# A change to a kernel

A Trainium2 kernel in raw Bass. Each change is traced through the code before it is run; then its result is given, and at the end why.

## The inputs

From the reference program:

~~~python
kernel_name = 'mk_vit_tower_postln_d1_tok_img768_r4_54e686'
~~~

The reference program's inputs, by name, type and shape:

~~~text
x: float32 [8, 3, 128, 128]
L0_tok_w_patch: float32 [768, 192]
L0_tok_b_patch: float32 [192]
L0_tok_g1: float32 [192]
L0_tok_beta1: float32 [192]
L0_tok_w_qkv: float32 [192, 2304]
L0_tok_w_out: float32 [768, 192]
L0_tok_b_out: float32 [192]
L0_tok_g2: float32 [192]
L0_tok_beta2: float32 [192]
L0_tok_w_ff1: float32 [192, 768]
L0_tok_b_ff1: float32 [768]
L0_tok_w_ff2: float32 [768, 192]
L0_tok_b_ff2: float32 [192]
L0_attn_w_qkv: float32 [192, 576]
L0_attn_b_qkv: float32 [576]
L0_attn_w_proj: float32 [192, 192]
L0_attn_b_proj: float32 [192]
L0_ffn_g1: float32 [192]
L0_ffn_b1: float32 [192]
L0_ffn_g2: float32 [192]
L0_ffn_b2: float32 [192]
L0_ffn_Wr: float32 [192]
L0_ffn_br: float32 []
L0_ffn_Wq: float32 [192, 192]
L0_ffn_bq: float32 [192]
L0_ffn_Wk: float32 [192, 192]
L0_ffn_bk: float32 [192]
L0_ffn_Wv: float32 [192, 192]
L0_ffn_bv: float32 [192]
L0_ffn_Wo: float32 [192, 192]
L0_ffn_bo: float32 [192]
L0_ffn_Wm: float32 [192, 192]
L0_ffn_bm: float32 [192]
L0_ffn_W1: float32 [192, 768]
L0_ffn_bf1: float32 [768]
L0_ffn_W2: float32 [768, 192]
L0_ffn_bf2: float32 [192]
~~~

## The kernel

This version passes the check below. Parts that the changes do not touch are left out, as marked.

~~~python
import concourse.bass as bass
import numpy as np
from concourse import mybir
from contextlib import ExitStack
IMAGES, CHANNELS, SIDE, PATCH = 8, 3, 128, 16
GRID = SIDE // PATCH
TOKENS = GRID * GRID
ALL = IMAGES * TOKENS
TILE = 128
PER_TILE = TILE // TOKENS
TILES = ALL // TILE
DIM = 192
HALF = DIM // 2
PATCH_DIM = CHANNELS * PATCH * PATCH
PATCH_CHUNKS = PATCH_DIM // 128
HEADS = 12
HEAD1 = 64
INNER = HEADS * HEAD1
INNER_CHUNKS = INNER // 128
HEAD = DIM // HEADS
CHUNK_HEADS = HEADS // 2
PAD = 32
MLP = 768
MLP_CHUNKS = MLP // 128
PICKED = max(1, int(round(0.15 * TOKENS)))
ALL_PICKED = IMAGES * PICKED
HEAD_ROWS = 64
# ... lines 28 to 34 stand in the diff
    at = 0
    for n, width in CONSTS.items():
        if n == name:
            return at, at + width
        at += width
    return 0, at
def vit_kernel(nc, A, out):
# ... lines 42 to 44 left out
    with ctx:
        (PATCHES, QKV, ATTEND, OUT, FF, QUANT, SCORES2, ATTEND2, PROJ, ROUTE, ATTEND3, FF3, END) = range(13)
        ALWAYS = (PATCHES, END)
        floor, ceiling = (nc.sbuf_base + 31) // 32 * 32, nc.sbuf_top
        placed = []
        def sb(name, shape, life, dtype=f32):
            width = int(np.prod(shape[1:])) * (2 if dtype == bf16 else 4)
            width = (width + 31) // 32 * 32
            at = floor
            for start, end, first, last in sorted(placed):
                if first <= life[1] and life[0] <= last and start < at + width and at < end:
                    at = end
            assert at + width <= ceiling, (name, at + width, ceiling)
            placed.append((at, at + width, *life))
            return nc.alloc_sbuf_tensor_at(name, shape, dtype, offset=at)
        def sem(name):
            return ctx.enter_context(nc.semaphore(name))
        stats = sb("stats", [128, TILES, 6], ALWAYS)
# ... lines 63 to 68 stand in the diff
        gm = sb("gm", [128, 3], ALWAYS)
        mx1, sum1, inv1, mx2, sum2, inv2, f2 = (sb(n, [128, TILES, HEADS], ALWAYS) for n in
                                                ("mx1", "sum1", "inv1", "mx2", "sum2", "inv2", "f2"))
        mx3, sum3, inv3 = (sb(n, [128, IMAGES], ALWAYS) for n in ("mx3", "sum3", "inv3"))
        wmax, wscale, winv = (sb(n, [128, 2], ALWAYS) for n in ("wmax", "wscale", "winv"))
        hmax = sb("hmax", [128, TILES + 1], ALWAYS)
        hs = sb("hs", [128, 3], ALWAYS)
# ... lines 76 to 79 left out
        ps_ = sb("ps_", [128, 2], ALWAYS)
# ... lines 81 to 83 left out
        (eneg, eneg1, score, less, tie, total, total_e, total_i, rank, rest, weight) = (
            sb(n, [128, TILES], ALWAYS) for n in
            ("eneg", "eneg1", "score", "less", "tie", "total", "total_e", "total_i", "rank", "rest", "weight"))
        ident = sb("ident", [128, 128], ALWAYS)
        ident_b = sb("ident_b", [128, 128], (PATCHES, ATTEND2), bf16)
        consts = sb("consts", [128, const_at("")[1]], (PATCHES, ATTEND3))
# ... lines 90 to 100 stand in the diff
        w_qkv2 = sb("w_qkv2", [HALF, 2, 3 * DIM], (PATCHES, OUT))
        w_proj = sb("w_proj", [128, 3, DIM], (PATCHES, OUT))
        w_qkv = sb("w_qkv", [HALF, 2, 3 * INNER], (PATCHES, ATTEND))
        xT = sb("xT", [128, TILES, PATCH_CHUNKS, TILE], (PATCHES, PATCHES))
# ... lines 105 to 108 left out
        def row(name):
            return rows[:, ROWS.index(name), :]
        def col(name, chunk):
            return cols[:, COLS.index(name), chunk:chunk + 1]
        same, before = const("same"), const("before")
        pick_at = const("pick").rearrange("p (t n) -> p t n", t=TILES)
        head_mask = const("head")[0:HALF, :]
        xhat = sb("xhat", [128, TILES, DIM], ALWAYS)
        t1 = sb("t1", [128, TILES, DIM], (PATCHES, OUT))
        t1b = sb("t1b", [128, TILES, DIM], (QKV, OUT))
        hT = sb("hT", [HALF, 2, ALL], (QKV, ATTEND))
# ... lines 120 to 124 left out
        t2 = sb("t2", [128, TILES, DIM], (OUT, FF))
        t2b = sb("t2b", [128, TILES, DIM], (OUT, FF))
        h2T = sb("h2T", [HALF, 2, ALL], (OUT, FF))
        ff = sb("ff", [128, MLP_CHUNKS, ALL], (FF, FF))
        h1 = sb("h1", [128, TILES, DIM], (FF, PROJ))
        h1b = sb("h1b", [128, TILES, DIM], (QUANT, PROJ))
# ... lines 131 to 136 left out
        qk2 = sb("qk2", [HALF, 4, ALL], (QUANT, SCORES2))
        v2 = sb("v2", [128, TILES, DIM], (QUANT, ATTEND2))
# ... lines 139 to 144 left out
        q3h = sb("q3h", [HALF, 2, IMAGES, HEAD_ROWS], (QUANT, ATTEND3))
        e2 = sb("e2", [128, TILES, CHUNK_HEADS, PER_TILE, TOKENS], (SCORES2, ATTEND2))
        p2 = sb("p2", [128, TILES, CHUNK_HEADS, PER_TILE * TOKENS], (ATTEND2, ATTEND2))
        p2q = sb("p2q", [128, TILES, CHUNK_HEADS, PER_TILE * TOKENS], (ATTEND2, ATTEND2), bf16)
        pT2 = sb("pT2", [128, TILES, CHUNK_HEADS, 128], (ATTEND2, ATTEND2), bf16)
        o_r = sb("o_r", [128, 3, TILES, PER_TILE, TOKENS], (ATTEND2, PROJ))
        o_q = sb("o_q", [128, 3, TILES, PER_TILE, TOKENS], (ATTEND2, PROJ), bf16)
        zpre = sb("zpre", [128, TILES, DIM], (PROJ, PROJ))
        z = sb("z", [128, TILES, DIM], (PROJ, END))
        zb = sb("zb", [128, TILES, DIM], (PROJ, END))
        nh = sb("nh", [128, TILES, DIM], (PROJ, ROUTE))
        ng = sb("ng", [128, TILES, DIM], (PROJ, ROUTE))
        n3 = sb("n3", [128, TILES, DIM], (PROJ, ATTEND3))
        nT = sb("nT", [HALF, 2, ALL], (PROJ, ATTEND3))
        score_b = sb("score_b", [128, TILES, 128], (ROUTE, ROUTE))
# ... lines 160 to 162 left out
        mixer = sb("mixer", [128, TILES, 128], (ROUTE, ATTEND3))
        picked = sb("picked", [128, TILES, ALL_PICKED], (ROUTE, ATTEND3))
        pickedT = sb("pickedT", [ALL_PICKED, ALL], (ROUTE, ATTEND3))
        mixT = sb("mixT", [HALF, 2, ALL], (ROUTE, ATTEND3))
# ... lines 167 to 173 stand in the diff
        o3T = sb("o3T", [HALF, 2, PER_TILE, TILES, PICKED], (ATTEND3, ATTEND3))
        a3 = sb("a3", [ALL_PICKED, DIM], (ATTEND3, ATTEND3))
        mixb = sb("mixb", [128, TILES, DIM], (ATTEND3, ATTEND3))
        mixz = sb("mixz", [128, TILES, DIM], (ATTEND3, ATTEND3))
        h4 = sb("h4", [128, TILES, DIM], (ATTEND3, END))
        h4z = sb("h4z", [128, TILES, DIM], (ATTEND3, END))
        h5T = sb("h5T", [HALF, 2, ALL], (FF3, END))
        ff3 = sb("ff3", [128, MLP_CHUNKS, ALL], (FF3, END))
        ypre = sb("ypre", [128, TILES, DIM], (END, END))
        y = sb("y", [128, TILES, DIM], (END, END))
        pairs = [ctx.enter_context(nc.psum_tensor(f"pair{i}", [128, 2, 512], f32)) for i in range(4)]
        def bank(i):
            return pairs[i // 2][:, i % 2, :]
        def split_chunks(ap):
            return ap[0:HALF, 0:2 * TILE].rearrange("p (c n) -> p c n", c=2)
        def tokens(t):
# ... lines 190 to 195 stand in the diff
        ld_x = [sem(f"ld_x{t}") for t in range(TILES)]
        ld_x0 = [sem(f"ld_x0_{g}") for g in range(3)]
        ld_wp = [sem(f"ld_wp{g}") for g in range(3)]
        ld = {n: sem("ld_" + n) for n in ("ident", "const", "rows", "rows_tok", "row0", "cols", "cols_ff", "w_qk", "w_v", "w_out", "w_ff1", "w_ff2",
# ... lines 200 to 217 stand in the diff
        OUT_BANK = [6, 7, 4, 5]
        block = ctx.enter_context(nc.Block())
        @block.sync
        def _(sp):
            third = PATCH_CHUNKS // 3
            for g in range(3):
                cc = slice(g * third, (g + 1) * third)
                sp.dma_start(w_patch[:, cc], A["w_patch"][:, cc]).then_inc(ld_wp[g], 16)
                sp.dma_start(xT[:, 0, cc], A["xT"][:, 0, cc]).then_inc(ld_x0[g], 16)
# ... lines 227 to 230 left out
            for m in range(2):
                half = slice(m * INNER, (m + 1) * INNER)
                sp.dma_start(w_qkv[:, :, half], A["w_qkv"][:, :, half]).then_inc(ld["w_qk"], 16)
            sp.dma_start(w_qkv[:, :, 2 * INNER:3 * INNER], A["w_qkv"][:, :, 2 * INNER:3 * INNER]).then_inc(ld["w_v"], 16)
            sp.dma_start(w_qkv2[:], A["w_qkv2"]).then_inc(ld["w_qkv2"], 16)
            sp.wait_ge(mk["zero"], 1)
            for r in range(4):
                sp.dma_start(w_proj[PAD * r:PAD * r + HEAD], A["w_proj"][r]).then_inc(ld["w_proj"], 16)
            sp.dma_start(consts[:], A["consts"]).then_inc(ld["const"], 16)
            sp.dma_start(cols_ff[:], A["cols_ff"]).then_inc(ld["cols_ff"], 16)
            sp.dma_start(rows[:, 1:3], A["rows"][1:3].rearrange("(a r) n -> a r n", a=1)
                         .to_broadcast([128, 2, DIM])).then_inc(ld["rows_tok"], 16)
            sp.dma_start(w_out[:], A["w_out"]).then_inc(ld["w_out"], 16)
            sp.dma_start(w_ff1[:], A["w_ff1"]).then_inc(ld["w_ff1"], 16)
# ... lines 245 to 251 stand in the diff
            sp.dma_start(W2[:], A["W2"]).then_inc(ld["W2"], 16)
            for t in range(TILES):
                sp.wait_ge(mk["y"], t + 1)
                sp.dma_start(out[tokens(t), :], y[:, t]).then_inc(stored, 16)
            sp.wait_ge(stored, 16 * TILES)
        @block.tensor
        def _(te):
            mm = nc.tensor.matmul
            def turn(dst, src, parts):
                return nc.tensor.transpose(dst, src, ident[0:parts, 0:parts])
            def turn_tile(src, t, where):
                for c in range(2):
                    last = turn(bank(where)[0:HALF, c * TILE:(c + 1) * TILE],
                                src[:, t, c * HALF:(c + 1) * HALF], 128)
                return last
# ... lines 267 to 295 left out
            def scores(t):
# ... lines 297 to 299 left out
                for h2 in range(INNER_CHUNKS):
                    for i in range(PER_TILE):
                        for r in range(2):
                            where, half, slot = place1(2 * h2 + r)
# ... lines 304 to 342 left out
            def attend(t):
                te.wait_ge(mk["v"], t + 1)
                te.wait_ge(mk["pT"], t + 1)
                for h2 in range(INNER_CHUNKS):
                    for r in range(2):
                        where, half, slot = place1(2 * h2 + r)
# ... lines 349 to 371 left out
            te.wait_ge(ld["w_out"], 16)
# ... lines 373 to 375 left out
            turn_p(3)
            project_out(1)
            attend(3)
# ... lines 379 to 387 stand in the diff
                        last = mm(bank(4 + n % 4)[:, 0:256], w[:, c, m * 128:(m + 1) * 128],
                                  src[:, c, half * 256:(half + 1) * 256], start=(c == 0), stop=(c == 1))
                    last.then_inc(done, 1)
            def down(t, w, src, done):
                for c in range(MLP_CHUNKS):
                    last = mm(bank(t)[:, 0:DIM], src[:, c, tokens(t)], w[:, c, :],
                              start=(c == 0), stop=(c == MLP_CHUNKS - 1))
                last.then_inc(done, 1)
# ... lines 396 to 409 stand in the diff
            te.wait_ge(mk["gelu"], 2 * MLP_CHUNKS)
            turn_spread(MAX_H, 4)
            for t in range(TILES):
                te.wait_ge(mk["hr"], t + 1)
                turn_tile(hr, t, t).then_inc(pe["hT"], 1)
            te.wait_ge(mk["wq"], 2)
            te.wait_ge(mk["hq"], 4)
            te.wait_ge(mk["scale"], 2)
# ... lines 418 to 444 left out
            def turn_p2(t):
                te.wait_ge(mk["p2"], t + 1)
                dst = bank(t).bitcast(bf16)
# ... lines 448 to 450 left out
            def attend2(t):
                te.wait_ge(mk["pT2"], t + 1)
                for h in range(HEADS):
                    for i in range(PER_TILE):
                        ii = slice(64 * i, 64 * i + 64)
                        half, slot = h // CHUNK_HEADS, h % CHUNK_HEADS
# ... lines 457 to 470 left out
            te.wait_ge(mk["pT2"], 4)
            turn_spread(MAX_O, 0)
            for t in range(TILES):
                te.wait_ge(mk["oq"], t // 2 + 1)
                for c in range(3):
                    last = mm(bank(t)[:, 0:DIM], o_q[:, c, t].rearrange("p i n -> p (i n)"), wproj_q[:, c, :],
# ... lines 477 to 510 stand in the diff
                last = turn(bank(0)[0:ALL_PICKED, tokens(t)], picked[:, t, :], 128)
            last.then_inc(pe["pickT"], 1)
            te.wait_ge(mk["nselT"], 1)
            for m in range(2):
                for c in range(2):
                    last = mm(bank(1)[0:HALF, m * ALL_PICKED:(m + 1) * ALL_PICKED],
                              w_ffn[:, WQ, c, m * HALF:(m + 1) * HALF], nselT[:, c, :],
# ... lines 518 to 529 stand in the diff
                for c in range(2):
# ... lines 531 to 536 stand in the diff
                    last = mm(bank(4 + t)[:, 0:DIM], mixT[:, c, tokens(t)], w_ffn[:, WM, c, :],
                              start=(c == 0), stop=(c == 1))
                last.then_inc(pe["mix"], 1)
            te.wait_ge(mk["p3"], 1)
            for t in range(TILES):
                last = turn(bank(2)[:, tokens(t)], p3[:, 2 * t:2 * t + 2, :].rearrange("p i j -> p (i j)"), 128)
            last.then_inc(pe["pT3"], 1)
            te.wait_ge(mk["pickT"], 1)
            te.wait_ge(mk["pT3"], 1)
# ... lines 546 to 553 left out
            te.wait_ge(mk["sub3"], 1)
            te.wait_ge(mk["o3T"], 2)
# ... lines 556 to 558 left out
            last.then_inc(pe["a3"], 1)
            te.wait_ge(mk["a3"], 1)
            for t in range(TILES):
                te.wait_ge(mk["mixz"], t + 1)
# ... lines 563 to 576 stand in the diff
        @block.gpsimd
        def _(pool):
            steps = [0]
            def step(ins):
                steps[0] += 1
                ins.then_inc(pool_step, 1)
                pool.wait_ge(pool_step, steps[0])
            def inverse_deviation(group):
                tt = GROUPS[group]
                pool.wait_ge(mk["var"], group + 1)
                nc.gpsimd.tensor_tensor(rstd[:, tt[0]:tt[-1] + 1], var_eps[:, tt[0]:tt[-1] + 1],
                                        power[:, 0:len(tt)], ALU.pow).then_inc(mk["rstd"], 1)
# ... lines 589 to 593 left out
            pool.wait_ge(ld["ident"], 16)
# ... lines 595 to 597 left out
            pool.wait_ge(ld["rows_tok"], 16)
            for t in range(TILES):
                nc.gpsimd.tensor_tensor(t1b[:, t], t1[:, t], row("b_out"), ALU.add).then_inc(mk["t1b"], 1)
            pool.wait_ge(mk["wscale"], 1)
            step(nc.gpsimd.tensor_scalar(wqkv_r[:], w_qkv2[:], winv[0:HALF, 0:1], ROUND, ALU.mult, ALU.add))
            nc.gpsimd.tensor_scalar(wqkv_q[:], wqkv_r[:], -ROUND, None, ALU.add).then_inc(mk["wq"], 1)
# ... lines 604 to 609 stand in the diff
                    nc.gpsimd.tensor_tensor(t2b[:, t], t2[:, t], row("b_ff2"), ALU.add).then_inc(mk["t2b"], 1)
            for t in range(TILES):
                pool.wait_ge(mk["h1"], t + 1)
                nc.gpsimd.tensor_tensor(h1b[:, t], h1[:, t], row("b_proj"), ALU.add).then_inc(mk["h1b"], 1)
            step(nc.gpsimd.memset(v_q[:], 0.0))
            step(nc.gpsimd.memset(q3h[:], 0.0))
            pool.wait_ge(mk["scale"], 3)
# ... lines 617 to 629 stand in the diff
                for t in (2 * g, 2 * g + 1):
                    pool.wait_ge(mk["zb"], t + 1)
                    nc.gpsimd.tensor_tensor(h4z[:, t], h4[:, t], zb[:, t], ALU.add).then_inc(mk["h4z"], 1)
# ... lines 633 to 635 left out
        def _(act):
            act.dma_start(rows[:, 0:1], A["rows"][0:1].rearrange("(a r) n -> a r n", a=1)
                          .to_broadcast([128, 1, DIM])).then_inc(ld["row0"], 16)
            act.dma_start(cols[:], A["cols"]).then_inc(ld["cols"], 16)
            def from_chunks(t, where, dst, scale, bias, done):
                for c in range(2):
                    last = nc.scalar.activation(dst[:, c, tokens(t)], split_chunks(bank(where))[:, c, :], ACT.Identity,
                                                scale=col(scale, c), bias=col(bias, c))
                last.then_inc(done, 1)
# ... lines 645 to 661 left out
            def keep_o(t):
                act.wait_ge(pe["o"], t + 1)
                nc.scalar.activation(oT1[:, :, t].rearrange("p c i n -> p i c n"),
                                     pairs[t % 2][:, :, 0:384].rearrange("p i (c n) -> p i c n", n=TOKENS),
                                     ACT.Copy).then_inc(mk["oT"], 1)
# ... lines 667 to 671 left out
            keep_pT(0)
            exp1(3)
            for t in range(TILES):
# ... lines 675 to 692 stand in the diff
                                     bias=-ROUND).then_inc(mk["hq"], 1)
            act.wait_ge(mk["scale"], 2)
            for m in range(4):
                act.wait_ge(pe["qk2"], m + 1)
                nc.scalar.activation(qk2[:, m, :], bank(4 + m)[0:HALF, :], ACT.Identity, scale=hs[0:HALF, 2:3],
                                     bias=col("bq2" if m < 2 else "bk2", m % 2)).then_inc(mk["qk2"], 1)
            act.wait_ge(mk["scale"], 3)
            nc.scalar.activation(qk_r[:, 0:2], qk2[:, 0:2], ACT.Identity, scale=qinv[0:HALF, 0:1],
                                 bias=round_bias[0:HALF, 0:1]).then_inc(mk["qkr"], 1)
# ... lines 702 to 704 left out
            for t in range(TILES):
                act.wait_ge(mk["sub2"], t + 1)
                nc.scalar.activation(e2[:, t], e2[:, t], ACT.Exp, scale=slog[:, 0:1]).then_inc(mk["exp2"], 1)
            for t in range(TILES):
                act.wait_ge(pe["pT2"], t + 1)
                nc.scalar.activation(pT2[:, t].rearrange("p h n -> p (h n)"), bank(t).bitcast(bf16)[:, 0:768],
                                     ACT.Copy).then_inc(mk["pT2"], 1)
            act.wait_ge(mk["scale"], 4)
            for g in range(2):
                nc.scalar.activation(o_r[:, :, 2 * g:2 * g + 2, 1, :].rearrange("p c t n -> p t c n"),
                                     pairs[3][:, g, 0:384].rearrange("p (t c n) -> p t c n", t=2, c=3),
                                     ACT.Identity, scale=os_[:, 4:5], bias=round_bias[:, 0:1]).then_inc(mk["or"], 1)
# ... lines 717 to 729 stand in the diff
            act.wait_ge(mk["sub3"], 1)
# ... lines 731 to 741 stand in the diff
            steps = [0]
            def step(ins):
                steps[0] += 1
                ins.then_inc(dve_step, 1)
                dve.wait_ge(dve_step, steps[0])
            def wide(ap, n):
                return ap.unsqueeze(len(ap.shape)).to_broadcast(list(ap.shape) + [n])
            def statistics(group, src):
                tt = GROUPS[group]
                for t in tt:
                    last = v.bn_stats(stats[:, t], src[:, t])
                step(last)
                for t in tt:
# ... lines 755 to 768 stand in the diff
                    dve.wait_ge(pe["wide"], nth)
                v.tensor_copy(spread[:, 0:width, :], wide(maxima, 128)).then_inc(mk["spread"], 1)
                dve.wait_ge(pe["wide"], nth + 1)
# ... lines 772 to 774 left out
            dve.wait_ge(ld["row0"], 16)
            for t in range(TILES):
                dve.wait_ge(pe["patch"], t + 1)
                v.tensor_tensor(t1[:, t], bank(t)[:, 0:DIM], row("b_patch"), ALU.add).then_inc(mk["t1"], 1)
# ... lines 779 to 789 left out
            def soft_scores(t):
                src = pairs[2 + t % 2][:, :, 0:384].rearrange("p r (s j) -> p r s j", j=TOKENS)
# ... lines 792 to 820 left out
                    v.tensor_tensor(t2[:, t], bank(OUT_BANK[t])[:, 0:DIM], t1b[:, t], ALU.add).then_inc(mk["t2"], 1)
# ... lines 822 to 837 left out
            v.tensor_tensor(hs[:, 2:3], hs[:, 0:1], wscale[:, 0:1], ALU.mult).then_inc(mk["scale"], 2)
# ... lines 839 to 841 left out
                v.scalar_tensor_tensor(out=v2[:, t], in0=bank(t)[:, 0:DIM], scalar=hs[:, 2:3], in1=row("bv2"),
                                       op0=ALU.mult, op1=ALU.add).then_inc(mk["v2"], 1)
# ... lines 844 to 862 left out
            for t in range(TILES):
                src = pairs[t][:, :, 0:384].rearrange("p i (h j) -> p i h j", j=TOKENS)
                m = mx2[:, t].rearrange("p (h i) -> p i h", i=2)
                dve.wait_ge(pe["scores2"], t + 1)
                step(v.tensor_reduce(m, src, X, ALU.max))
                v.tensor_tensor(e2[:, t].rearrange("p h i j -> p i h j"), src, wide(m, TOKENS),
                                ALU.subtract).then_inc(mk["sub2"], 1)
            for t in range(TILES):
                dve.wait_ge(mk["exp2"], t + 1)
                last = v.tensor_reduce(sum2[:, t], e2[:, t].rearrange("p h i j -> p (h i) j"), X, ALU.add)
            step(last)
            step(v.reciprocal(inv2[:], sum2[:]))
            step(v.tensor_reduce(pmax[:], inv2[:].rearrange("p t n -> p (t n)"), X, ALU.max))
# ... lines 876 to 885 stand in the diff
            for g in range(2):
                for i in range(PER_TILE):
                    dve.wait_ge(pe["o2"], 2 * g + 2)
# ... lines 889 to 895 left out
            v.tensor_tensor(os_[:, 4:5], os_[:, 3:4], os_[:, 0:1], ALU.mult).then_inc(mk["scale"], 1)
            dve.wait_ge(mk["scale"], 4)
            for g in range(2):
                step(v.tensor_scalar(o_r[:, :, 2 * g:2 * g + 2, 0, :].rearrange("p c t n -> p t c n"),
                                     pairs[2][:, g, 0:384].rearrange("p (t c n) -> p t c n", t=2, c=3),
                                     os_[:, 4:5], ROUND, ALU.mult, ALU.add))
# ... lines 902 to 925 stand in the diff
                v.scalar_tensor_tensor(out=below[:, t], in0=s, scalar=score[:, t:t + 1], in1=same,
                                       op0=ALU.is_lt, op1=ALU.mult, accum_out=less[:, t:t + 1])
                last = v.scalar_tensor_tensor(out=equal[:, t], in0=s, scalar=score[:, t:t + 1], in1=before,
# ... lines 929 to 931 left out
            for t in range(TILES):
                v.tensor_scalar(picked[:, t, :], pick_at[:, t, :], rank[:, t:t + 1], None,
                                ALU.is_equal).then_inc(mk["picked"], 1)
# ... lines 935 to 939 left out
            step(v.tensor_scalar(total_e[:], total[:], 1e-6, None, ALU.add))
            step(v.reciprocal(total_i[:], total_e[:]))
            step(v.tensor_tensor(weight[:], score[:], total_i[:], ALU.mult))
# ... lines 943 to 957 stand in the diff
                                ALU.mult).then_inc(mk["q3h"], 1)
            dve.wait_ge(pe["scores3"], 1)
            src = bank(3).rearrange("p (n j) -> p n j", j=TOKENS)
            step(v.tensor_reduce(mx3[:], src, X, ALU.max))
            v.tensor_tensor(p3[:], src, wide(mx3[:], TOKENS), ALU.subtract).then_inc(mk["sub3"], 1)
            dve.wait_ge(mk["exp3"], 1)
            step(v.tensor_reduce(sum3[:], p3[:], X, ALU.add))
            step(v.reciprocal(inv3[:], sum3[:]))
            v.tensor_tensor(p3[:], p3[:], wide(inv3[:], TOKENS), ALU.mult).then_inc(mk["p3"], 1)
            for t in range(TILES):
# ... lines 968 to 973 stand in the diff
            dve.wait_ge(pe["o3"], 1)
            for i in range(PER_TILE):
                src = bank(i)[0:HALF, :].rearrange("p (a b) -> p a b", b=64)[:, :, 0:60].rearrange("p a (h q) -> p a h q", q=PICKED)
# ... lines 977 to 979 left out
                v.tensor_reduce(o3T[:, :, i], o3m[:, i].rearrange("p (c t) (h q) -> p c t q h", c=2, q=PICKED),
                                X, ALU.add).then_inc(mk["o3T"], 1)
            dve.wait_ge(pe["a3"], 1)
            v.tensor_tensor(a3[:], bank(3)[0:ALL_PICKED, 0:DIM], row("bo")[0:ALL_PICKED, :], ALU.add).then_inc(mk["a3"], 1)
# ... lines 984 to 986 left out
                    v.tensor_tensor(h4[:, t], bank(4 + t)[:, 0:DIM], mixz[:, t], ALU.add).then_inc(mk["h4"], 1)
# ... lines 988 to 995 left out
def kernel(**inputs):
# ... lines 997 to 1001 left out
    ffn = lambda n: a["L0_ffn_" + n]
    def chunks(w, rows):
        return w.reshape(-1, rows, w.shape[1]).transpose(1, 0, 2)
# ... lines 1005 to 1019 left out
    arrays = {
        "xT": x,
        "w_patch": chunks(tok("w_patch"), 128),
        "w_qkv": chunks(tok("w_qkv"), HALF),
        "w_out": chunks(tok("w_out"), 128),
        "w_ff1": chunks(tok("w_ff1"), HALF),
        "w_ff2": chunks(tok("w_ff2"), 128),
# ... lines 1027 to 1038 stand in the diff
        "cols_ff": np.stack([column(tok("b_ff1"), 128), column(ffn("bf1"), 128)], axis=1),
        "ident": np.eye(128, dtype=np.float32),
        "consts": np.concatenate([table[n] for n in CONSTS], axis=1).astype(np.float32),
    }
# ... lines 1043 to 1045 left out
    A = {k: nc.dram_tensor("in_" + k, v.shape, f32, kind="ExternalInput").ap() for k, v in arrays.items()}
# ... lines 1047 to 1050 left out
~~~

## The check

Each version is built for the chip and then run in the instruction-level simulator with its race detector on. The run must end, and the outputs must be finite and agree with the reference within bounds. A version can fail by a data race, a semaphore race, a deadlock, NaN or inf, wrong values, a read of memory that it has not written, or a refusal by the build. The simulator fills memory that was never written with NaN and refuses most reads of bytes that still belong to an earlier tile.

## Change 1, to the kernel above

~~~diff
--- before.py
+++ after.py
@@ -28,7 +28,7 @@
 EPS = 1e-5
 QMAX = 127.0
 ROUND = 12582912.0
-ROWS = ["b_patch", "b_out", "b_ff2", "bv2", "b_proj", "g1", "b1", "bo", "bm", "bf2"]
+ROWS = ["b_patch", "b_out", "b_ff2", "bv2", "b_proj", "g1", "b1", "bo", "bm", "bf2", "bv3"]
 COLS = ["g1", "beta1", "g2", "beta2", "bq2", "bk2", "bq3", "bk3", "ffn_g1", "ffn_b1", "ffn_g2", "ffn_b2"]
 CONSTS = {"same": 128, "before": 128, "pick": TILES * ALL_PICKED, "head": CHUNK_HEADS}
 def const_at(name):
@@ -63,6 +63,8 @@
         mv = sb("mv", [128, TILES, 2], ALWAYS)
         var_eps = sb("var_eps", [128, TILES], ALWAYS)
         rstd = sb("rstd", [128, TILES], ALWAYS)
+        var_n = sb("var_n", [128, TILES], ALWAYS)
+        rstd_n = sb("rstd_n", [128, TILES], ALWAYS)
         power = sb("power", [128, TILES], ALWAYS)
         round_bias = sb("round_bias", [128, 1], ALWAYS)
         spread = sb("spread", [128, 3, 128], ALWAYS)
@@ -90,11 +92,12 @@
         rows = sb("rows", [128, len(ROWS), DIM], ALWAYS)
         cols = sb("cols", [HALF, len(COLS), 2], ALWAYS)
         cols_ff = sb("cols_ff", [128, 2, MLP_CHUNKS], ALWAYS)
-        row_v3 = sb("row_v3", [128, DIM + 2], (PATCHES, ROUTE))
+        br = sb("br", [128, 1], ALWAYS)
+        minus_br = sb("minus_br", [128, 1], ALWAYS)
         W1 = sb("W1", [HALF, 2, MLP], ALWAYS)
         W2 = sb("W2", [128, MLP_CHUNKS, DIM], ALWAYS)
         w_ffn = sb("w_ffn", [HALF, 4, 2, DIM], (PATCHES, ATTEND3))
-        w_v3 = sb("w_v3", [HALF, 2, DIM + 2], (PATCHES, ROUTE))
+        w_v3 = sb("w_v3", [HALF, 2, DIM + 1], (PATCHES, ROUTE))
         w_ff1 = sb("w_ff1", [HALF, 2, MLP], (PATCHES, FF))
         w_ff2 = sb("w_ff2", [128, MLP_CHUNKS, DIM], (PATCHES, FF))
         w_out = sb("w_out", [128, INNER_CHUNKS, DIM], (PATCHES, OUT))
@@ -167,7 +170,7 @@
         nselT = sb("nselT", [HALF, 2, ALL_PICKED], (ROUTE, ATTEND3))
         q3 = sb("q3", [HALF, 2, IMAGES, PICKED], (ROUTE, ATTEND3))
         k3 = sb("k3", [HALF, 2, ALL], (ROUTE, ATTEND3))
-        v3 = sb("v3", [128, TILES, DIM + 2], (ROUTE, ATTEND3))
+        v3 = sb("v3", [128, TILES, DIM], (ROUTE, ATTEND3))
         p3 = sb("p3", [128, IMAGES, TOKENS], (ATTEND3, ATTEND3))
         pT3 = sb("pT3", [128, TILES, 128], (ATTEND3, ATTEND3))
         o3m = sb("o3m", [HALF, PER_TILE, 2 * TILES, CHUNK_HEADS * PICKED], (ATTEND3, ATTEND3))
@@ -190,6 +193,8 @@
             return slice(t * TILE, (t + 1) * TILE)
         def image(t, i):
             return slice((PER_TILE * t + i) * TOKENS, (PER_TILE * t + i + 1) * TOKENS)
+        def own_picks(ap, t):
+            return ap.rearrange("p (i t q) -> p i t q", i=PER_TILE, t=TILES)[:, :, t, :]
         def place1(h):
             chunk, r = h // 2, h % 2
             return r, (chunk + r) % 2, chunk // 2
@@ -200,18 +205,18 @@
                                           "w_qkv2", "w_proj", "w_ffn", "W1", "W2")}
         pe = {n: sem("pe_" + n) for n in (
             "patch", "xhatT", "qk", "scores", "v", "pT", "o", "out", "x2T", "ff1", "ff2", "wide",
-            "hT", "qk2", "v2", "scores2", "pT2", "o2", "proj", "scoreT", "nT", "k3", "v3", "mixT", "nsel",
+            "hT", "qk2", "v2", "scores2", "pT2", "o2", "proj", "logit", "scoreT", "nT", "k3", "v3", "mixT", "nsel",
             "pickT", "q3", "mix", "scores3", "pT3", "o3", "a3", "spread", "x4T", "W1", "W2")}
         mk = {n: sem("mk_" + n) for n in (
             "t1", "var", "rstd", "xhat", "hT", "qk", "sub", "exp", "p", "v", "pT", "oT", "t2", "h2T", "gelu", "h1",
             "spread", "scale", "wscale", "t1b", "t2b", "wq", "hr", "hq", "qk2", "v2", "qkr", "qq", "kq", "kd", "ka",
-            "or", "vr", "vq", "sub2", "exp2", "p2", "pT2", "oq", "h1b", "zpre", "z", "nh", "n3", "eneg", "score_b", "mixer",
-            "picked", "nT", "k3", "v3", "mixT", "nselT", "pickT", "q3h", "sub3", "exp3", "p3", "pT3", "o3T", "a3",
+            "or", "vr", "vq", "sub2", "exp2", "f2", "p2_last", "p2", "pT2", "oq", "h1b", "zpre", "z", "nh", "rstd_n", "n3", "minus_br", "eneg", "score_b", "mixer",
+            "picked", "nT", "k3", "v3", "mixT", "nselT", "pickT", "q3", "q3h", "sub3", "exp3", "p3", "pT3", "o3T", "a3",
             "mixz", "h4", "zb", "h4z", "h5T", "gelu3", "ypre", "y", "zero", "identb", "cmp")}
         dve_step, act_step, pool_step = sem("dve_step"), sem("act_step"), sem("pool_step")
         stored = sem("stored")
-        GROUPS = [[0], [1], [2], [3], [0, 1], [2, 3], [0, 1, 2, 3], [0, 1, 2, 3], [0, 1], [2, 3], [0], [1], [2], [3]]
-        LN1, LN2, LNZ, LNN, LN4, LNY = 0, 4, 6, 7, 8, 10
+        GROUPS = [[0], [1], [2], [3], [0, 1], [2, 3], [0, 1], [2, 3], [0, 1], [2, 3], [0], [1], [2], [3]]
+        LN1, LN2, LNZ, LN4, LNY = 0, 4, 6, 8, 10
         MAX_W, MAX_H, MAX_QKV, MAX_P, MAX_O = range(5)
         MAX_WIDTH = [2, 1, 3, 1, 1]
         V_PAIR = [0, 1, 1, 2]
@@ -245,7 +250,7 @@
             sp.dma_start(w_ff2[:], A["w_ff2"]).then_inc(ld["w_ff2"], 16)
             sp.dma_start(rows[:, 3:], A["rows"][3:].rearrange("(a r) n -> a r n", a=1)
                          .to_broadcast([128, len(ROWS) - 3, DIM])).then_inc(ld["rows"], 16)
-            sp.dma_start(row_v3[:], A["row_v3"].to_broadcast([128, DIM + 2])).then_inc(ld["rows"], 16)
+            sp.dma_start(br[:], A["br"].to_broadcast([128, 1])).then_inc(ld["rows"], 16)
             sp.dma_start(w_v3[:], A["w_v3"]).then_inc(ld["w_ffn"], 16)
             sp.dma_start(w_ffn[:], A["w_ffn"]).then_inc(ld["w_ffn"], 16)
             sp.dma_start(W1[:], A["W1"]).then_inc(ld["W1"], 16)
@@ -379,9 +384,15 @@
             te.wait_ge(mk["v"], 4)
             project_out(2)
             project_out(3)
-            def up(half, w, src, first_ready, done, freed):
+            def turn_half(half, normed, turned):
+                for t in (2 * half, 2 * half + 1):
+                    te.wait_ge(mk["xhat"], normed + t + 1)
+                    turn_tile(xhat, t, t).then_inc(turned, 1)
+            def up(half, w, src, done, freed, normed, turned):
                 for m in range(MLP_CHUNKS):
                     n = half * MLP_CHUNKS + m
+                    if half == 0 and m == MLP_CHUNKS // 2:
+                        turn_half(1, normed, turned)
                     if n >= 4:
                         te.wait_ge(freed, n - 3)
                     for c in range(2):
@@ -396,14 +407,11 @@
             te.wait_ge(mk["oT"], 4)
             te.wait_ge(ld["w_ff1"], 16)
             te.wait_ge(ld["w_ff2"], 16)
+            turn_half(0, 4, pe["x2T"])
+            te.wait_ge(mk["t2"], 4)
             for half in range(2):
-                for t in (2 * half, 2 * half + 1):
-                    te.wait_ge(mk["xhat"], 4 + t + 1)
-                    turn_tile(xhat, t, t).then_inc(pe["x2T"], 1)
                 te.wait_ge(mk["h2T"], 2 * half + 2)
-                if half == 0:
-                    te.wait_ge(mk["t2"], 4)
-                up(half, w_ff1, h2T, 4, pe["ff1"], mk["gelu"])
+                up(half, w_ff1, h2T, pe["ff1"], mk["gelu"], 4, pe["x2T"])
             for t in range(TILES):
                 te.wait_ge(mk["gelu"], MLP_CHUNKS * (t // 2 + 1))
                 down(t, w_ff2, ff, pe["ff2"])
@@ -477,34 +485,38 @@
                               start=(c == 0), stop=(c == 2))
                 last.then_inc(pe["proj"], 1)
             WQ, WK, WO, WM = range(4)
-            te.wait_ge(mk["zpre"], 4)
             for t in range(TILES):
                 te.wait_ge(mk["nh"], t + 1)
                 turn_tile(nh, t, t).then_inc(pe["nT"], 1)
             te.wait_ge(ld["w_ffn"], 32)
+            te.wait_ge(mk["nT"], 4)
+            for t in range(TILES):
+                for c in range(2):
+                    last = mm(bank(3)[:, t:t + 1], nT[:, c, tokens(t)], w_v3[:, c, DIM:DIM + 1],
+                              start=(c == 0), stop=(c == 1))
+            last.then_inc(pe["logit"], 1)
             te.wait_ge(mk["oq"], 2)
             for t in range(TILES):
-                te.wait_ge(mk["nT"], t + 1)
-                for c in range(2):
-                    last = mm(bank(4 + t)[:, 0:DIM + 2], nT[:, c, tokens(t)], w_v3[:, c, :],
+                for c in range(2):
+                    last = mm(bank(4 + t)[:, 0:DIM], nT[:, c, tokens(t)], w_v3[:, c, 0:DIM],
                               start=(c == 0), stop=(c == 1))
                 last.then_inc(pe["v3"], 1)
+            te.wait_ge(mk["score_b"], 1)
+            for t in range(TILES):
+                last = turn(bank(2)[:, tokens(t)], score_b[:, t, :], 128)
+            last.then_inc(pe["scoreT"], 1)
             for m in range(2):
                 for c in range(2):
                     last = mm(bank(m)[0:HALF, :], w_ffn[:, WK, c, m * HALF:(m + 1) * HALF], nT[:, c, :],
                               start=(c == 0), stop=(c == 1))
                 last.then_inc(pe["k3"], 1)
-            te.wait_ge(mk["score_b"], 1)
-            for t in range(TILES):
-                last = turn(bank(2)[:, tokens(t)], score_b[:, t, :], 128)
-            last.then_inc(pe["scoreT"], 1)
             te.wait_ge(mk["n3"], 4)
-            te.wait_ge(mk["picked"], 4)
-            for c in range(2):
-                for t in range(TILES):
-                    last = mm(bank(3)[0:HALF, c * ALL_PICKED:(c + 1) * ALL_PICKED],
-                              n3[:, t, c * HALF:(c + 1) * HALF], picked[:, t, :],
-                              start=(t == 0), stop=(t == TILES - 1))
+            te.wait_ge(mk["eneg"], 1)
+            for t in range(TILES):
+                te.wait_ge(mk["picked"], t + 1)
+                for c in range(2):
+                    last = mm(own_picks(bank(3)[0:HALF, c * ALL_PICKED:(c + 1) * ALL_PICKED], t),
+                              n3[:, t, c * HALF:(c + 1) * HALF], own_picks(picked[:, t, :], t), start=True, stop=True)
             last.then_inc(pe["nsel"], 1)
             te.wait_ge(mk["k3"], 2)
             for t in range(TILES):
@@ -518,12 +530,14 @@
                               start=(c == 0), stop=(c == 1))
             last.then_inc(pe["q3"], 1)
             te.wait_ge(mk["v3"], 4)
-            for t in range(TILES):
+            def mix(t):
                 te.wait_ge(mk["mixer"], t + 1)
                 for c in range(2):
                     last = mm(bank(4 + t)[0:HALF, c * TILE:(c + 1) * TILE], n3[:, t, c * HALF:(c + 1) * HALF],
                               mixer[:, t, :], start=True, stop=True)
                 last.then_inc(pe["mixT"], 1)
+            mix(0)
+            mix(1)
             te.wait_ge(mk["q3h"], 2)
             for n in range(IMAGES):
                 t, i = n % TILES, n // TILES
@@ -531,6 +545,8 @@
                     last = mm(bank(3)[64 * c:64 * c + 64, image(t, i)], q3h[:, c, n, :],
                               k3[:, c, image(t, i)], start=True, stop=True)
             last.then_inc(pe["scores3"], 1)
+            mix(2)
+            mix(3)
             for t in range(TILES):
                 te.wait_ge(mk["mixT"], t + 1)
                 for c in range(2):
@@ -563,14 +579,11 @@
                 mm(bank(4 + t)[:, 0:DIM], pickedT[:, tokens(t)], a3[:, :], start=True, stop=True).then_inc(pe["spread"], 1)
             te.wait_ge(ld["W1"], 16)
             te.wait_ge(ld["W2"], 16)
+            turn_half(0, 8, pe["x4T"])
+            te.wait_ge(mk["h4"], 4)
             for half in range(2):
-                for t in (2 * half, 2 * half + 1):
-                    te.wait_ge(mk["xhat"], 8 + t + 1)
-                    turn_tile(xhat, t, t).then_inc(pe["x4T"], 1)
                 te.wait_ge(mk["h5T"], 2 * half + 2)
-                if half == 0:
-                    te.wait_ge(mk["h4"], 4)
-                up(half, W1, h5T, 8, pe["W1"], mk["gelu3"])
+                up(half, W1, h5T, pe["W1"], mk["gelu3"], 8, pe["x4T"])
             for t in range(TILES):
                 te.wait_ge(mk["gelu3"], MLP_CHUNKS * (t // 2 + 1))
                 down(t, W2, ff3, pe["W2"])
@@ -604,6 +617,7 @@
             step(nc.gpsimd.tensor_scalar(wproj_r[:], w_proj[:], winv[:, 1:2], ROUND, ALU.mult, ALU.add))
             nc.gpsimd.tensor_scalar(wproj_q[:], wproj_r[:], -ROUND, None, ALU.add).then_inc(mk["wq"], 1)
             pool.wait_ge(ld["rows"], 32)
+            nc.gpsimd.tensor_scalar(minus_br[:], br[:], -1.0, None, ALU.mult).then_inc(mk["minus_br"], 1)
             for g in range(2):
                 inverse_deviation(LN2 + g)
                 for t in (2 * g, 2 * g + 1):
@@ -617,13 +631,22 @@
             step(nc.gpsimd.tensor_scalar(v_r[:], v2[:], qinv[:, 2:3], ROUND, ALU.mult, ALU.add))
             nc.gpsimd.tensor_scalar(v_q[:, :, :, 0:HEAD], v_r[:].rearrange("p t (h d) -> p t h d", d=HEAD), -ROUND, None,
                                     ALU.add).then_inc(mk["vq"], 1)
-            inverse_deviation(LNZ)
-            inverse_deviation(LNN)
+            pool.wait_ge(mk["f2"], 1)
+            nc.gpsimd.tensor_tensor(p2[:, TILES - 1].rearrange("p h (i j) -> p (h i) j", j=TOKENS),
+                                    e2[:, TILES - 1].rearrange("p h i j -> p (h i) j"),
+                                    f2[:, TILES - 1].unsqueeze(2).to_broadcast([128, HEADS, TOKENS]),
+                                    ALU.mult).then_inc(mk["p2_last"], 1)
+            for g in range(2):
+                pool.wait_ge(mk["var"], LNZ + g + 1)
+                nc.gpsimd.tensor_tensor(rstd_n[:, 2 * g:2 * g + 2], var_n[:, 2 * g:2 * g + 2], power[:, 0:2],
+                                        ALU.pow).then_inc(mk["rstd_n"], 1)
+                inverse_deviation(LNZ + g)
             for t in range(TILES):
                 pool.wait_ge(mk["nh"], t + 1)
                 step(nc.gpsimd.tensor_tensor(ng[:, t], nh[:, t], row("g1"), ALU.mult))
                 nc.gpsimd.tensor_tensor(n3[:, t], ng[:, t], row("b1"), ALU.add).then_inc(mk["n3"], 1)
             for t in range(TILES):
+                pool.wait_ge(mk["z"], t + 1)
                 nc.gpsimd.tensor_tensor(zb[:, t], z[:, t], row("bf2"), ALU.add).then_inc(mk["zb"], 1)
             for g in range(2):
                 inverse_deviation(LN4 + g)
@@ -675,18 +698,23 @@
                 keep_o(t)
                 if t + 1 < TILES:
                     keep_pT(t + 1)
-            def gelus(half, src, dst, which, done):
+            def keep_half(half, turned, dst, scale, bias, done):
+                for t in (2 * half, 2 * half + 1):
+                    act.wait_ge(turned, t + 1)
+                    from_chunks(t, t, dst, scale, bias, done)
+            def gelus(half, src, dst, which, done, *second_half):
                 for m in range(MLP_CHUNKS):
                     n = half * MLP_CHUNKS + m
+                    if half == 0 and m == MLP_CHUNKS // 2:
+                        keep_half(1, *second_half)
                     act.wait_ge(src, n + 1)
                     nc.scalar.activation(dst[:, m, half * 256:(half + 1) * 256], bank(4 + n % 4)[:, 0:256], ACT.Gelu,
                                          bias=cols_ff[:, which, m:m + 1]).then_inc(done, 1)
             act.wait_ge(ld["cols_ff"], 16)
+            turned = (pe["x2T"], h2T, "g2", "beta2", mk["h2T"])
+            keep_half(0, *turned)
             for half in range(2):
-                for t in (2 * half, 2 * half + 1):
-                    act.wait_ge(pe["x2T"], t + 1)
-                    from_chunks(t, t, h2T, "g2", "beta2", mk["h2T"])
-                gelus(half, pe["ff1"], ff, 0, mk["gelu"])
+                gelus(half, pe["ff1"], ff, 0, mk["gelu"], *turned)
             for t in range(TILES):
                 act.wait_ge(pe["hT"], t + 1)
                 nc.scalar.activation(hq[:, :, tokens(t)], split_chunks(bank(t)), ACT.Copy,
@@ -717,13 +745,22 @@
             for t in range(TILES):
                 act.wait_ge(pe["nT"], t + 1)
                 from_chunks(t, t, nT, "ffn_g1", "ffn_b1", mk["nT"])
-            act.wait_ge(mk["v3"], 4)
-            nc.scalar.activation(eneg[:], v3[:, :, DIM], ACT.Exp, scale=-1.0).then_inc(mk["eneg"], 1)
+            act.wait_ge(pe["logit"], 1)
+            act.wait_ge(mk["minus_br"], 1)
+            nc.scalar.activation(eneg[:], bank(3)[:, 0:TILES], ACT.Exp, scale=-1.0, bias=minus_br[:]).then_inc(mk["eneg"], 1)
             for m in range(2):
                 act.wait_ge(pe["k3"], m + 1)
                 nc.scalar.activation(k3[:, m, :], bank(m)[0:HALF, :], ACT.Identity, bias=col("bk3", m)).then_inc(mk["k3"], 1)
+            act.wait_ge(pe["nsel"], 1)
+            nc.scalar.activation(nselT[:].rearrange("p c n -> p (c n)"), bank(3)[0:HALF, 0:2 * ALL_PICKED],
+                                 ACT.Copy).then_inc(mk["nselT"], 1)
             act.wait_ge(pe["pickT"], 1)
             nc.scalar.activation(pickedT[:], bank(0)[0:ALL_PICKED, :], ACT.Copy).then_inc(mk["pickT"], 1)
+            act.wait_ge(pe["q3"], 1)
+            for c in range(2):
+                nc.scalar.activation(q3[:, c].rearrange("p n q -> p (n q)"),
+                                     bank(1)[0:HALF, c * ALL_PICKED:(c + 1) * ALL_PICKED], ACT.Identity,
+                                     bias=col("bq3", c)).then_inc(mk["q3"], 1)
             for t in range(TILES):
                 act.wait_ge(pe["mixT"], t + 1)
                 nc.scalar.activation(mixT[:, :, tokens(t)], split_chunks(bank(4 + t)), ACT.Copy).then_inc(mk["mixT"], 1)
@@ -731,11 +768,10 @@
             nc.scalar.activation(p3[:], p3[:], ACT.Exp, scale=HEAD ** -0.5).then_inc(mk["exp3"], 1)
             act.wait_ge(pe["pT3"], 1)
             nc.scalar.activation(pT3[:].rearrange("p t n -> p (t n)"), bank(2), ACT.Copy).then_inc(mk["pT3"], 1)
+            turned = (pe["x4T"], h5T, "ffn_g2", "ffn_b2", mk["h5T"])
+            keep_half(0, *turned)
             for half in range(2):
-                for t in (2 * half, 2 * half + 1):
-                    act.wait_ge(pe["x4T"], t + 1)
-                    from_chunks(t, t, h5T, "ffn_g2", "ffn_b2", mk["h5T"])
-                gelus(half, pe["W1"], ff3, 1, mk["gelu3"])
+                gelus(half, pe["W1"], ff3, 1, mk["gelu3"], *turned)
         @block.vector
         def _(dve):
             v = nc.vector
@@ -755,14 +791,14 @@
                     last = v.bn_aggr(mv[:, t], stats[:, t])
                 step(last)
                 g = slice(tt[0], tt[-1] + 1)
-                v.tensor_scalar(var_eps[:, g], mv[:, g, 1], EPS, None, ALU.add).then_inc(mk["var"], 1)
-            def centre(group, t, src, dst):
+                return v.tensor_scalar(var_eps[:, g], mv[:, g, 1], EPS, None, ALU.add)
+            def centre(t, src, dst, factor):
+                return v.tensor_scalar(dst[:, t], src[:, t], mv[:, t, 0:1], factor[:, t:t + 1], ALU.subtract, ALU.mult)
+            def layernorm(group, src, dst, done):
+                statistics(group, src).then_inc(mk["var"], 1)
                 dve.wait_ge(mk["rstd"], group + 1)
-                return v.tensor_scalar(dst[:, t], src[:, t], mv[:, t, 0:1], rstd[:, t:t + 1], ALU.subtract, ALU.mult)
-            def layernorm(group, src, dst, done):
-                statistics(group, src)
                 for t in GROUPS[group]:
-                    centre(group, t, src, dst).then_inc(done, 1)
+                    centre(t, src, dst, rstd).then_inc(done, 1)
             def global_max(nth, maxima, dst, where):
                 width = MAX_WIDTH[nth]
                 if nth > 0:
@@ -876,10 +912,14 @@
             global_max(MAX_P, pmax[:], gm[:, 0:1], 0)
             step(scale_of(ps_[:, 0:1], gm[:, 0:1]))
             step(v.reciprocal(ps_[:, 1:2], ps_[:, 0:1]))
-            step(v.tensor_scalar(f2[:], inv2[:], ps_[:, 1:2], None, ALU.mult))
-            for t in range(TILES):
-                step(v.tensor_tensor(p2[:, t].rearrange("p h (i j) -> p (h i) j", j=TOKENS),
-                                     e2[:, t].rearrange("p h i j -> p (h i) j"), wide(f2[:, t], TOKENS), ALU.mult))
+            v.tensor_scalar(f2[:], inv2[:], ps_[:, 1:2], None, ALU.mult).then_inc(mk["f2"], 1)
+            dve.wait_ge(mk["f2"], 1)
+            for t in range(TILES):
+                if t < TILES - 1:
+                    step(v.tensor_tensor(p2[:, t].rearrange("p h (i j) -> p (h i) j", j=TOKENS),
+                                         e2[:, t].rearrange("p h i j -> p (h i) j"), wide(f2[:, t], TOKENS), ALU.mult))
+                else:
+                    dve.wait_ge(mk["p2_last"], 1)
                 v.tensor_scalar(p2q[:, t], p2[:, t], ROUND, ROUND, ALU.add, ALU.subtract).then_inc(mk["p2"], 1)
             step(v.tensor_tensor(os_[:, 0:1], qs[:, 2:3], ps_[:, 0:1], ALU.mult))
             step(v.tensor_scalar(os_[:, 1:2], os_[:, 0:1], 1.0 / QMAX, None, ALU.mult))
@@ -902,24 +942,31 @@
                 dve.wait_ge(mk["or"], g + 1)
                 v.tensor_scalar(o_q[:, :, 2 * g:2 * g + 2], o_r[:, :, 2 * g:2 * g + 2], -ROUND, None, ALU.add).then_inc(mk["oq"], 1)
             step(v.tensor_tensor(hs[:, 2:3], os_[:, 2:3], wscale[:, 1:2], ALU.mult))
-            for t in range(TILES):
-                dve.wait_ge(pe["proj"], t + 1)
-                dve.wait_ge(mk["h1b"], t + 1)
-                v.scalar_tensor_tensor(out=zpre[:, t], in0=bank(t)[:, 0:DIM], scalar=hs[:, 2:3], in1=h1b[:, t],
-                                       op0=ALU.mult, op1=ALU.add).then_inc(mk["zpre"], 1)
-            dve.wait_ge(mk["zpre"], 4)
-            layernorm(LNZ, zpre, z, mk["z"])
-            dve.wait_ge(mk["z"], 4)
-            statistics(LNN, z)
-            for t in range(TILES):
-                centre(LNN, t, z, nh).then_inc(mk["nh"], 1)
-            for t in range(TILES):
-                dve.wait_ge(pe["v3"], t + 1)
-                v.tensor_tensor(v3[:, t], bank(4 + t)[:, 0:DIM + 2], row_v3[:], ALU.add).then_inc(mk["v3"], 1)
+            for g in range(2):
+                gg = slice(2 * g, 2 * g + 2)
+                for t in (2 * g, 2 * g + 1):
+                    dve.wait_ge(pe["proj"], t + 1)
+                    dve.wait_ge(mk["h1b"], t + 1)
+                    v.scalar_tensor_tensor(out=zpre[:, t], in0=bank(t)[:, 0:DIM], scalar=hs[:, 2:3], in1=h1b[:, t],
+                                           op0=ALU.mult, op1=ALU.add).then_inc(mk["zpre"], 1)
+                dve.wait_ge(mk["zpre"], 2 * g + 2)
+                step(statistics(LNZ + g, zpre))
+                v.scalar_tensor_tensor(out=var_n[:, gg], in0=var_eps[:, gg], scalar=EPS, in1=mv[:, gg, 1],
+                                       op0=ALU.mult, op1=ALU.add).then_inc(mk["var"], 1)
+            for g in range(2):
+                dve.wait_ge(mk["rstd_n"], g + 1)
+                for t in (2 * g, 2 * g + 1):
+                    centre(t, zpre, nh, rstd_n).then_inc(mk["nh"], 1)
+            dve.wait_ge(mk["rstd"], LNZ + 2)
+            for t in range(TILES):
+                centre(t, zpre, z, rstd).then_inc(mk["z"], 1)
             dve.wait_ge(mk["eneg"], 1)
             step(v.tensor_scalar(eneg1[:], eneg[:], 1.0, None, ALU.add))
             step(v.reciprocal(score[:], eneg1[:]))
             v.tensor_copy(score_b[:], wide(score[:], 128)).then_inc(mk["score_b"], 1)
+            for t in range(TILES):
+                dve.wait_ge(pe["v3"], t + 1)
+                v.tensor_tensor(v3[:, t], bank(4 + t)[:, 0:DIM], row("bv3"), ALU.add).then_inc(mk["v3"], 1)
             dve.wait_ge(pe["scoreT"], 1)
             for t in range(TILES):
                 s = bank(2)[:, tokens(t)]
@@ -943,15 +990,8 @@
             for t in range(TILES):
                 v.scalar_tensor_tensor(out=mixer[:, t], in0=sTm[:, t], scalar=weight[:, t:t + 1], in1=ident[:],
                                        op0=ALU.mult, op1=ALU.add).then_inc(mk["mixer"], 1)
-            dve.wait_ge(pe["nsel"], 1)
-            v.tensor_copy(nselT[:].rearrange("p c n -> p (c n)"), bank(3)[0:HALF, 0:2 * ALL_PICKED]).then_inc(mk["nselT"], 1)
-            dve.wait_ge(pe["q3"], 1)
             for c in range(2):
-                last = v.tensor_scalar(q3[:, c].rearrange("p n q -> p (n q)"),
-                                       bank(1)[0:HALF, c * ALL_PICKED:(c + 1) * ALL_PICKED],
-                                       col("bq3", c), None, ALU.add)
-            step(last)
-            for c in range(2):
+                dve.wait_ge(mk["q3"], c + 1)
                 v.tensor_tensor(q3h[:, c, :, 0:CHUNK_HEADS * PICKED].rearrange("p n (h q) -> p n h q", q=PICKED),
                                 q3[:, c].unsqueeze(2).to_broadcast([HALF, IMAGES, CHUNK_HEADS, PICKED]),
                                 head_mask.unsqueeze(1).unsqueeze(3).to_broadcast([HALF, IMAGES, CHUNK_HEADS, PICKED]),
@@ -968,6 +1008,7 @@
                 dve.wait_ge(pe["mix"], t + 1)
                 last = v.tensor_tensor(mixb[:, t], bank(4 + t)[:, 0:DIM], row("bm"), ALU.add)
             step(last)
+            dve.wait_ge(mk["z"], 4)
             for t in range(TILES):
                 v.scalar_tensor_tensor(out=mixz[:, t], in0=mixb[:, t], scalar=rest[:, t:t + 1], in1=z[:, t],
                                        op0=ALU.mult, op1=ALU.add).then_inc(mk["mixz"], 1)
@@ -1027,12 +1068,12 @@
         "w_qkv2": chunks(qkv_w, HALF),
         "w_proj": att("w_proj").reshape(3, 4, HEAD, DIM).transpose(1, 2, 0, 3),
         "w_ffn": np.stack([chunks(ffn(n), HALF) for n in ("Wq", "Wk", "Wo", "Wm")], axis=1),
-        "w_v3": chunks(np.concatenate([ffn("Wv")] + [ffn("Wr")[:, None]] * 2, axis=1), HALF),
-        "row_v3": np.concatenate([ffn("bv")] + [ffn("br").reshape(1)] * 2).reshape(1, -1),
+        "w_v3": chunks(np.concatenate([ffn("Wv"), ffn("Wr")[:, None]], axis=1), HALF),
+        "br": ffn("br").reshape(1, 1),
         "W1": chunks(ffn("W1"), HALF),
         "W2": chunks(ffn("W2"), 128),
         "rows": np.stack([tok("b_patch"), tok("b_out"), tok("b_ff2"), qkv_b[2 * DIM:], att("b_proj"), ffn("g1"),
-                          ffn("b1"), ffn("bo"), ffn("bm"), ffn("bf2")]),
+                          ffn("b1"), ffn("bo"), ffn("bm"), ffn("bf2"), ffn("bv")]),
         "cols": np.stack([column(v, HALF) for v in (tok("g1"), tok("beta1"), tok("g2"), tok("beta2"), qkv_b[:DIM],
                                                     qkv_b[DIM:2 * DIM], ffn("bq"), ffn("bk"), ffn("g1"), ffn("b1"), ffn("g2"),
                                                     ffn("b2"))], axis=1),
~~~

### Trace

**Step 1. Hunks in order.**
- `ROWS` gains "bv3" (11 rows). `var_n`, `rstd_n`, `br` and `minus_br` are added, `row_v3` goes. `w_v3` becomes DIM+1 wide, `v3` DIM wide.
- `own_picks` is added, with semaphores "logit", "f2", "p2_last", "rstd_n", "minus_br" and "q3". GROUPS 6 and 7 become halves, and LNN goes.
- Sync: `br` is loaded in place of `row_v3`.
- Tensor: `turn_half` sits inside `up`; logits go to bank 3; `k3` moves behind `scoreT`; `nsel` is split per tile; `mix(2)` and `mix(3)` follow `scores3`.
- Pool: `minus_br`, `p2[:, 3]`, `rstd_n`, and a wait on z.
- Act: `keep_half`, `eneg` from PSUM, `nselT`, `q3`.
- Vector: `statistics` now returns its last instruction and `centre` changes signature; fused z/nh; p2 tile 3 handed off; `v3` moved.
- Host: arrays follow.

**Step 2. Is the fused normalisation the same function?** With variance s, z = (x-m)/sqrt(s+e) has mean 0 and variance s/(s+e). Normalising again gives (x-m)/sqrt(s+e(s+e)). The code forms `var_eps*EPS + mv[:, gg, 1]`, exactly s+e(s+e), and Pool raises it to the same `power` as before. The values agree.

**Step 3. Do the var and rstd counts hold?** `layernorm` increments var once per group through `statistics(group, src).then_inc(mk["var"], 1)`. Groups 0 to 5 give 6. For LNZ, `step(statistics(...))` uses `dve_step`, and the `var_n` instruction increments var: 7, then 8. Pool waits `LNZ + g + 1` = 7, 8. `inverse_deviation` waits the same values and raises rstd to 7, 8; DVE waits `LNZ + 2` = 8. LN4 = 8 then expects 9 and 10, which follow. The LN1 and LN2 calls are in left-out lines; since `centre` changed signature and `statistics` no longer increments var itself, and those lines did not change, they are taken to go through `layernorm`.

`var_n` reads `var_eps` behind a step, and mv was stepped inside `statistics`. Group 1 writes mv columns 2 and 3 only, so Pool's and DVE's use of group 0 is untouched.

**Step 4. zpre has life (PROJ, PROJ), yet z now reads it late. Can a ROUTE buffer overwrite it first?** ROUTE buffers are `score_b`, `picked`, `mixer`, `k3`, `v3`, `nselT` and others. `score_b` and `v3` are written on DVE after the four z centres. `k3` is written by Act after `pe["k3"]`, which now comes behind `te.wait_ge(mk["score_b"], 1)`, itself behind z in DVE's FIFO. `nselT` needs `picked`, later still. Moving `k3` behind `scoreT` closes this. `eneg` is ALWAYS, so Act's early write is harmless.

**Step 5. PSUM around PROJ.** The wait on zpre 4 is gone from TensorE. nh 1 is incremented only after DVE passed `dve.wait_ge(mk["zpre"], 2 * g + 2)` for g=1, so every bank 0..3 read has finished before the first nh transpose.

Bank 3 in order: proj, nh transpose, logits, nsel, scores3. Logits wait nT 4 (Act finished the transposes). Each logit group opens with `start=(c == 0)`; the Trainium skill's PSUM page says this clears bits of the whole bank but not data, and groups are sequential, so columns 0..2 survive. nsel waits eneg 1, after Act's read. scores3 comes after `te.wait_ge(mk["nselT"], 1)`, after Act's next read. A one-column fp32 output at 4-byte offsets respects the PSUM rules; no printed rule asks an even count for fp32.

Banks 4..7: `v3` waits oq 2, and oq waits both `or` halves. `mix` waits v3 4.

**Step 6. Per-tile nsel.** PICKED = 10, ALL_PICKED = 80, viewed as (2, 4, 10). For t=0 the columns are 0..9 and 40..49; t=2: 20..29 and 60..69; t=3: 30..39 and 70..79. Together they cover 80. Image n uses `n % TILES` as tile and `n // TILES` as i, so block n = 4i+t matches. Rows of other tiles must have contributed zero, because picks of image n come from its own tile. Each product is one complete matmul with start, so cleared bits do no harm. Output and moving shapes are both 2×10.

**Step 7. Does moving nselT and q3 to Act make a cycle?** Act order: eneg, k3, nselT, pickT, q3, mixT, exp3. TensorE order: logit, v3, scoreT, k3, nsel, pickT, q3, mix 0 and 1, scores3, mix 2 and 3. DVE order: eneg, score_b, v3, scoreT, picked, mixer, q3h, scores3. eneg precedes score_b, which precedes k3. q3 precedes q3h 1 and 2, which precede scores3. Act stands at mixT 3 and 4 while TensorE emits scores3, which needs nothing further from Act; mixers 3 and 4 already exist. No cycle. Bank 1's later o3 writer follows q3h 2, hence Act's q3 reads.

**Step 8. p2 tile 3 on Pool.** Pool waits f2 1; f2 follows inv2, which follows sum2, which waited exp2 4, so `e2[:, 3]` is complete. Shapes are [128, 12, 64] on all sides, all SBUF. DVE needs nothing from Pool between vq and f2 that Pool issues later. DVE waits `p2_last` before quantising, so later reuse of those bytes through DVE is ordered also.

**Step 9. The interleaved halves.** TensorE: tiles 0 and 1 turned, n=0,1,2 into banks 4,5,6, then tiles 2 and 3 into banks 2 and 3, then n=3 into bank 7; n=4 waits gelu 1. Act: h2T 1 and 2, gelu n=0,1,2, then x2T 3 and 4, already sent before n=3. Half 1 waits h2T 4. `*turned` matches `keep_half`'s arguments. Banks 2 and 3 are free: oT 4 in the first use; pT3 and a3 in the second. Act writes h2T columns 256..511 while TensorE reads 0..255: disjoint bytes.

**Step 10. Remaining operands.** `br` shares the rows semaphore, and Pool waits 32, both DMAs. `minus_br` is waited by Act, and exp(-logit-br) is right. "bv3" is the eleventh row, stacked last on the host, and `rows[:, 3:]` loads it; DVE reaches its use long after Pool's rows wait, through minus_br and eneg. ALWAYS grows by 896 bytes padded while `row_v3` frees 800 up to ROUTE; the total cannot be formed. Placement shifts slightly for h5T against ATTEND3 buffers, which the printed lines do not settle.

**Step 11. Weighing.** No fault is established. The riskiest new access is the late read of zpre, closed by `te.wait_ge(mk["score_b"], 1)` standing before `k3`. What remains uncertain is shifted placement and hidden callers. The forecast is that the version passes.

Verdict before the run: it passes the check (chance of passing: 87 in 100).

### Result

The version passed the check.

## Why change 1 passed

A near version failed with a data race:

~~~text
RaceCondition: Single-core race (core 0)
READ(z_152) without proper synchronization with prior op WRITE(z_152) which is DVE instruction #172, but this READ is only synchronized with DVE instructions through #171.
Prior Instruction I-1842 : DVE TensorScalarPtr wait:S[mk_rstd]>=8 out=[dt.float32@z_152_set:[[768, 128], [1, 192]]] in=[dt.float32@zpre_151_set:[[768, 128], [1, 192]], dt.float32@mv_50_set:[[8, 128], [1, 1]], dt.float32@rstd_52_set:[[4, 128], [1, 1]]] op0=AluOpType.subtract reverse0=False op1=AluOpType.mult reverse1=False apply_transpose=False is_tensor_scalar_addr=False is_scalar_tensor_tensor=False is_tensor_tensor_scan=False negate_second_output=False  update:S[mk_z]++1
[cut]
~~~

From that version to this one:

~~~diff
--- before.py
+++ after.py
@@ -647,4 +647,5 @@
                 nc.gpsimd.tensor_tensor(n3[:, t], ng[:, t], row("b1"), ALU.add).then_inc(mk["n3"], 1)
             for t in range(TILES):
+                pool.wait_ge(mk["z"], t + 1)
                 nc.gpsimd.tensor_tensor(zb[:, t], z[:, t], row("bf2"), ALU.add).then_inc(mk["zb"], 1)
             for g in range(2):
@@ -1008,4 +1009,5 @@
                 last = v.tensor_tensor(mixb[:, t], bank(4 + t)[:, 0:DIM], row("bm"), ALU.add)
             step(last)
+            dve.wait_ge(mk["z"], 4)
             for t in range(TILES):
                 v.scalar_tensor_tensor(out=mixz[:, t], in0=mixb[:, t], scalar=rest[:, t:t + 1], in1=z[:, t],
~~~

The weakest place is z. In the old kernel `nh` was computed from z behind `dve.wait_ge(mk["z"], 4)`, so Pool's `pool.wait_ge(mk["nh"], t + 1)` also covered z. Now nh comes from `zpre` and all four nh centres precede the four z centres on DVE. A wait on nh no longer says anything about z, and Pool's `zb` addition reads z.

The line that keeps it right is `pool.wait_ge(mk["z"], t + 1)`: trips 1 to 4 wait for 1 to 4, one increment per z centre.

The near version lacks it. Its message names the writer, the centre from `zpre` that waits `mk_rstd` >= 8, which is the first z centre, as DVE #172, with the reader ordered only through #171. The reader is cut off. It is likely Pool's first `zb` read: Pool has waited nh 4, and the last nh centre stands directly before the first z centre. The rule, that a read must be synchronised with the earlier write, comes from the message.

The other added line, `dve.wait_ge(mk["z"], 4)`, stands before the `mixz` read on DVE itself, directly behind `step(last)`, which already waits for a later DVE instruction than the z centres. The Trainium skill says program order does not make a same-engine read-after-write safe. Whether the checker would fail without that line alone is not run.

On a chip. No chip run of this version is shown, and a pass in the simulator leaves that open.

The trace in hindsight. The forecast was right, but its reasons miss the main risk. Step 1 lists Pool's "a wait on z" and no later step traces it; the new DVE wait on z is not mentioned. Step 11 names the late read of `zpre` as riskiest, whereas the near version failed on z. Step 4's `zpre` argument holds on the printed lines. The recounts agree: var 7 and 8, 80 pick columns, 896 bytes added, 800 freed. Step 3 rested on left-out LN1 and LN2 calls and step 7 on the left-out o3 writer. The pass settles, for the simulator, the doubts about hidden callers and shifted placement left open in step 11.

To carry over. When a derived result is rewired to an earlier source and its producer's order is swapped, check each reader of the bypassed buffer that relied on the derived result's semaphore: it needs a wait that covers the write of the bypassed buffer, such as one on that buffer's own semaphore.
